# A change to a kernel

A Trainium2 kernel in raw Bass. Each change is traced through the code before it is run; then its result is given, and at the end why.

## The inputs

From the reference program:

~~~python
kernel_name = 'mk_flamingo_gated_d1_seqx_r4_1c551d'
~~~

The reference program's inputs, by name, type and shape:

~~~text
x: float32 [32, 128, 256]
ctx_768: float32 [32, 128, 192]
g_xattn: float32 [1]
g_ffn: float32 [1]
L0_xattn_Wq: float32 [256, 1024]
L0_xattn_Wk: float32 [192, 1024]
L0_xattn_Wv: float32 [192, 1024]
L0_xattn_Wo: float32 [1024, 256]
L0_xattn_bo: float32 [256]
L0_ffn_gate_w: float32 [8, 256]
L0_ffn_fc1_w: float32 [8, 1024, 256]
L0_ffn_fc1_b: float32 [8, 1, 1024]
L0_ffn_fc2_w: float32 [8, 1024, 256]
L0_ffn_fc2_b: float32 [8, 1, 256]
~~~

## The kernel

This version passes the check below. Parts that the changes do not touch are left out, as marked.

~~~python
import concourse.bass as bass
from concourse import mybir
from contextlib import ExitStack
P = 128
B, S, D, DE = 32, 128, 256, 192
HEADS, DH = 16, 64
INNER = HEADS * DH
E, H = 8, 1024
N = B * S
CAP = 2 * ((N + E - 1) // E)
EPS = 1e-5
SCALE = 1.0 / 8.0
GB = 4
NG = B // GB
TOK = GB * S
NP = HEADS // 2
DK = D // P
HALF = INNER // 2
R2 = DE - P
HK = H // P
NHI = E * CAP // P
EH = CAP // P
PAD = 1
BIG = 65536.0
V_AHEAD = 2
def pass_gate(eng, sem):
    eng.sem_inc(sem, 1)
class Steps:
    def __init__(self, eng, sem):
        self.eng, self.sem, self.base, self.n = eng, sem, 0, 0
    def mark(self, ins):
        ins.then_inc(self.sem, 1)
        self.n += 1
        return self.n
    def after(self, n=None):
        self.eng.wait_ge(self.sem, self.base + (self.n if n is None else n))
    def enter(self, base):
        self.base, self.n = base, 0
MISC_PREV = {1: ["O0", "O1"], 2: ["XA", "XB"], 3: ["LG"], 4: ["PR"], 7: ["T0", "T1"]}
def jobs_of(has_prev, has_next):
    out = []
    for j in range(NP):
        out += [("Q", j), ("K", j)]
        if has_next or j < NP - V_AHEAD:
            out += [("V", j)]
        if has_next and j == NP - 1:
            out += [("FA", 0), ("FB", 0)]
        if has_prev:
            out += [(m, 0) for m in MISC_PREV.get(j, [])]
    return out
def gated_block(nc, x, ctxT, g_x, g_f, wq, wk, wv, wo, bo, gateT, fc1T, fc1b, fc2, fc2b, out):
    f32 = mybir.dt.float32
    xn2_dram = nc.dram_tensor("xn2_rows", [N + PAD, D], f32, kind="Internal").ap()
    x_v = x.rearrange("b p d -> p b d")
    out_v = out.rearrange("b p d -> p b d")
    out_rows = out.rearrange("b p d -> (b p) d")
    xn2_v = xn2_dram[0:N, :].rearrange("(b p) d -> p b d", p=P)
    with ExitStack() as keep:
        def sem(name):
            return keep.enter_context(nc.semaphore(name))
        table = keep.enter_context(nc.sbuf_tensor("table", [P, 2, 2, NHI], f32))
        running = keep.enter_context(nc.sbuf_tensor("running", [P, 2, GB + 1, E], f32))
        tanh_g = keep.enter_context(nc.sbuf_tensor("tanh_g", [P, 2], f32))
        ident = keep.enter_context(nc.sbuf_tensor("ident", [P, P], f32))
        w1_raw = keep.enter_context(nc.sbuf_tensor("w1_raw", [P, DK, H], f32))
        w2_raw = keep.enter_context(nc.sbuf_tensor("w2_raw", [P, HK, D], f32))
        w1_split = [keep.enter_context(nc.sbuf_tensor(f"w1_split{n}", [P, DK, H], mybir.dt.float32r)) for n in range(2)]
        w2_split = [keep.enter_context(nc.sbuf_tensor(f"w2_split{n}", [P, HK, D], mybir.dt.float32r)) for n in range(2)]
        keep2 = keep.enter_context(nc.sbuf_tensor("keep2", [P, E, EH], f32))
        shared = (keep2, table, running, tanh_g, ident, w1_raw, w2_raw, w1_split, w2_split)
        with ExitStack() as ctx:
            attention(nc, ctx, sem, x_v, out_v, xn2_v, xn2_dram, ctxT, g_x, g_f, wq, wk, wv, wo, bo, gateT, fc1T, fc2, shared)
        with ExitStack() as ctx:
            experts(nc, ctx, sem, out_rows, xn2_dram, fc1T, fc1b, fc2, fc2b, shared)
def keep_warm(nc, bank, lhsT, rhs, count):
    for _ in range(count):
        nc.tensor.matmul(bank[:, 0:rhs.shape[-1]], lhsT, rhs, start=True, stop=True)
def load_expert(sp, fc1T, fc2, e, w1_raw, w2_raw, done_sem):
    sp.dma_start(w1_raw[:, :, :], fc1T[bass.ds(e, 1), :, :].rearrange("o (k p) h -> p (o k) h", p=P)).then_inc(done_sem, 16)
    sp.dma_start(w2_raw[:, :, :], fc2[bass.ds(e, 1), :, :].rearrange("o (k p) d -> p (o k) d", p=P)).then_inc(done_sem, 16)
def attention(nc, ctx, sem, x_v, out_v, xn2_v, xn2_dram, ctxT, g_x, g_f, wq, wk, wv, wo, bo, gateT, fc1T, fc2, shared):
    f32, f32r, i32, u32 = mybir.dt.float32, mybir.dt.float32r, mybir.dt.int32, mybir.dt.uint32
    ALU, ACT, AX = mybir.AluOpType, mybir.ActivationFunctionType, mybir.AxisListType.X
    def sb(name, shape, dt=f32):
        return ctx.enter_context(nc.sbuf_tensor(name, shape, dt))
    keep2, table, running, tanh_g, ident, w1_raw, w2_raw, w1_split, w2_split = shared
    (wq_h, wq_l), (wo_h, wo_l) = w1_split, w2_split
    wk_h, wk_l, wk_d = (sb(n, [P, INNER], f32r) for n in ("wk_h", "wk_l", "wk_d"))
    wk_e = sb("wk_e", [R2, INNER], f32r)
    wv_h, wv_l, wv_d = (sb(n, [P, INNER], f32r) for n in ("wv_h", "wv_l", "wv_d"))
    wv_e = sb("wv_e", [R2, INNER], f32r)
    v_sb = sb("v_sb", [P, 2, GB, HALF])
    xT_h, xT_l = sb("xT_h", [P, DK, TOK], f32r), sb("xT_l", [P, DK, TOK], f32r)
    cv_h, cv_l, cv_d = (sb(n, [P, TOK], f32r) for n in ("cv_h", "cv_l", "cv_d"))
    ck_h, ck_l, ck_d = (sb(n, [P, TOK], f32r) for n in ("ck_h", "ck_l", "ck_d"))
    c_raw = sb("c_raw", [P, 2, TOK])
    c_tmp = sb("c_tmp", [P, TOK], f32r)
    work = sb("work", [P, 2 * 1024])
    probs = [work[:, 0:1024].rearrange("p (s k) -> p s k", s=8), sb("probs_odd", [P, 2 * GB, P])]
    xn2T = work[:, 1024:2048].rearrange("p (k t) -> p k t", k=DK)
    onehot_lo = work[:, 1024:2048].rearrange("p (s k) -> p s k", s=8)
    rows = sb("rows", [P, 4, GB, D])
    xn, xr, x1, xn2 = (rows[:, n] for n in range(4))
    flat_rows = rows.rearrange("p a b d -> p a (b d)")
    wv_raw, wk_raw = [work[:, 0:INNER], flat_rows[:, 1]], [flat_rows[:, 2], flat_rows[:, 3]]
    hi_vals = rows[:, 3].rearrange("p b (two c) -> p (b two) c", two=2)
    q_sb, k_sb = sb("q_sb", [P, TOK]), sb("k_sb", [P, TOK])
    pT = sb("pT", [P, 2, 2, TOK])
    aT_h, aT_l = sb("aT_h", [P, NP, TOK], f32r), sb("aT_l", [P, NP, TOK], f32r)
    tri, ones, iota = (sb(n, [P, P]) for n in ("tri", "ones", "iota"))
    bias_o = sb("bias_o", [P, D])
    gate_sb = sb("gate_sb", [P, DK, E])
    zrow = sb("zrow", [PAD, D])
    stats1, mv1, rstd1 = sb("stats1", [P, GB, 6]), sb("mv1", [P, GB, 2]), sb("rstd1", [P, GB])
    stats2, mv2, rstd2 = sb("stats2", [P, GB, 6]), sb("mv2", [P, GB, 2]), sb("rstd2", [P, GB])
    var1, var2, mhalf = sb("var1", [P, GB]), sb("var2", [P, GB]), sb("mhalf", [P, GB])
    negmax = sb("negmax", [P, 2, 8])
    sums = sb("sums", [P, 2, 8])
    rsum = sb("rsum", [P, 8])
    logits, top, topi = sb("logits", [P, GB, E]), sb("top", [P, GB, E]), sb("topi", [P, GB, E], u32)
    choice = sb("choice", [P, 2, GB])
    mask = sb("mask", [P, 2, GB, E])
    gates, gdiff, gexp, gden = sb("gates", [P, 2, GB]), sb("gdiff", [P, GB]), sb("gexp", [P, GB]), sb("gden", [P, GB])
    place, loc, late, slot = sb("place", [P, 2, GB, E]), sb("loc", [P, 2, GB]), sb("late", [P, 2, GB]), sb("slot", [P, 2, GB])
    ranks = sb("ranks", [P, 2 * 2 * GB * E])
    sloti, hl_i = sb("sloti", [P, 2, GB], i32), sb("hl_i", [P, 2, 2, GB], i32)
    hl = sb("hl", [P, 2, 2, GB])
    token = sb("token", [P, GB])
    rank = sb("rank", [P, E, EH])
    lower_half = sb("lower_half", [P, 1])
    def ps(name):
        return ctx.enter_context(nc.psum_tensor(name, [P, TOK], f32))
    proj = [ps("proj0"), ps("proj1")]
    score = [ps("score0"), ps("score1")]
    probT = [ps("probT0"), ps("probT1")]
    av = [ps("av0"), ps("av1")]
    (
        s_consts, s_wo_in, s_c_in, s_x_in, s_xr_in, s_small_in, s_zeros_out, s_w_hi,
        s_w_lo, s_tanh, s_bias_o, s_zrow, s_q_ready, s_k_ready, s_v_ready, s_s_ready, s_pt_ready,
        s_av_ready, s_o_ready, s_xt_ready, s_lg_ready, s_pr_ready, s_tb_ready, s_f_ready, s_at_hi,
        s_f_hi, s_q_done, s_k_done, s_v_done, s_pt_done0, s_pt_done1, s_at_split, s_f_split, s_negmax,
# ... lines 142 to 156 left out
    def done(job, g):
        kind, j = job
        return {
            "Q": (s_q_done, 8 * g + j + 1), "K": (s_k_done, 8 * g + j + 1), "V": (s_v_done, 8 * g + j + V_AHEAD + 1),
            "O0": (s_o_done, 2 * g - 1), "O1": (s_o_done, 2 * g), "XA": (s_xa_done, g), "XB": (s_xb_done, g),
            "LG": (s_lg_done, g), "PR": (s_pr_done, g), "T0": (s_tb_done, 2 * g + 1), "T1": (s_tb_done, 2 * g + 2),
            "FA": (s_f_split, 2 * g + 3), "FB": (s_f_split, 2 * g + 4),
        }[kind]
    def bank_of(job, jobs):
        return proj[jobs.index(job) % 2]
    def onehots(engine, j, batches=range(GB)):
        for b in batches:
            n = j * GB + b
            engine.tensor_scalar(onehot_lo[:, n, :], iota[:, :], hl[:, 1, j, b:b + 1], None, ALU.is_equal)
            engine.tensor_scalar(hi_vals[:, n, 0:NHI], iota[:, 0:NHI], hl[:, 0, j, b:b + 1],
                                 token[:, b:b + 1], ALU.is_equal, ALU.mult)
            last = engine.tensor_scalar(hi_vals[:, n, NHI:2 * NHI], iota[:, 0:NHI], hl[:, 0, j, b:b + 1],
                                        gates[:, j, b:b + 1], ALU.is_equal, ALU.mult)
        return last
    block = ctx.enter_context(nc.Block())
    @block.sync
    def _(sp):
        def load_x(g, dst, done_sem):
            sp.dma_start(rows[:, dst], x_v[:, bass.ds(g * GB, GB), :]).then_inc(done_sem, 16)
        def load_ctx(g):
            cols = bass.ds(g * TOK, TOK)
            sp.dma_start(c_raw[:, 0, :], ctxT[0:P, cols]).then_inc(s_c_in, 16)
            sp.dma_start(c_raw[0:R2, 1, :], ctxT[P:DE, cols]).then_inc(s_c_in, 16)
            sp.dma_start(c_raw[R2:P, 1, :], ctxT[P:DE, cols]).then_inc(s_c_in, 16)
        load_x(0, 0, s_x_in)
        load_ctx(0)
        def load_kv(w, dst, half, done_sem):
            cols = slice(half * HALF, (half + 1) * HALF)
            sp.dma_start(dst[:, 0:HALF], w[0:P, cols]).then_inc(done_sem, 16)
            sp.dma_start(dst[0:R2, HALF:INNER], w[P:DE, cols]).then_inc(done_sem, 16)
            sp.dma_start(dst[R2:P, HALF:INNER], w[P:DE, cols]).then_inc(done_sem, 16)
        for half in range(2):
            cols = slice(half * HALF, (half + 1) * HALF)
            load_kv(wv, wv_raw[half], half, s_wv_in[half])
            sp.dma_start(w1_raw[:, :, cols], wq[:, cols].rearrange("(k p) n -> p k n", p=P)).then_inc(s_wq_in[half], 16)
            load_kv(wk, wk_raw[half], half, s_wk_in[half])
        for k, (src, n) in enumerate(((g_x, 0), (g_f, 1))):
            sp.dma_start(tanh_g[:, n:n + 1], src.rearrange("(o n) -> o n", o=1).to_broadcast([P, 1])).then_inc(s_small_in, 16)
        sp.dma_start(bias_o[:, :], bo.rearrange("(o n) -> o n", o=1).to_broadcast([P, D])).then_inc(s_small_in, 16)
        sp.dma_start(gate_sb[:, :, :], gateT.rearrange("(k p) e -> p k e", p=P)).then_inc(s_small_in, 16)
        sp.dma_start(w2_raw[:, :, :], wo.rearrange("(j p) n -> p j n", p=P)).then_inc(s_wo_in, 16)
        sp.wait_ge(s_zrow, 1)
        sp.dma_start(xn2_dram[N:N + PAD, :], zrow[:, :]).then_inc(s_zeros_out, 16)
        def iteration(g, nxt, has_prev):
            if nxt is not None:
                sp.wait_ge(s_f_ready, 2 * g + 2)
                load_x(nxt, 0, s_x_in)
                sp.wait_ge(s_cv_ready, g + 1)
                load_ctx(nxt)
            if has_prev:
                if not isinstance(g, int) or g > 1:
                    sp.wait_ge(s_o_done, 2 * g - 2)
                load_x(g - 1, 1, s_xr_in)
                store(g - 1, g)
        def store(g, whole):
            sp.wait_ge(s_stats2, whole)
            sp.dma_start(out_v[:, bass.ds(g * GB, GB), :], x1).then_inc(s_x1_out, 16)
            sp.wait_ge(s_xn2_ready, whole)
            sp.dma_start(xn2_v[:, bass.ds(g * GB, GB), :], xn2).then_inc(s_xn2_out, 16)
        iteration(0, 1, False)
        sp.wait_ge(s_w_lo, 2)
        sp.wait_ge(s_w_rest, 4)
        load_expert(sp, fc1T, fc2, 0, w1_raw, w2_raw, s_e0_in)
        iteration(1, 2, True)
        with sp.Fori(2, NG - 1) as g:
            iteration(g, g + 1, True)
        iteration(NG - 1, None, True)
        sp.wait_ge(s_o_done, 2 * NG - 2)
        load_x(NG - 1, 1, s_xr_in)
        store(NG - 1, NG + 1)
        sp.wait_ge(s_x1_out, 16 * NG)
        sp.wait_ge(s_xn2_out, 16 * NG)
        sp.wait_ge(s_zeros_out, 16)
        sp.wait_ge(s_x_in, 16 * NG)
        sp.wait_ge(s_c_in, 48 * NG)
    @block.gpsimd
    def _(pool):
        me = Steps(pool, s_pool_self)
        me.mark(nc.gpsimd.memset(ident[:, :], 0.0))
        me.mark(nc.gpsimd.memset(tri[:, :], 1.0))
        nc.gpsimd.memset(ones[:, :], 1.0)
        me.mark(nc.gpsimd.memset(lower_half[:, :], 0.0))
        nc.gpsimd.memset(mhalf[:, :], -0.5)
        nc.gpsimd.memset(running[:, :, :, :], 0.0)
        me.mark(nc.gpsimd.memset(table[:, :, :, :], 0.0))
        nc.gpsimd.memset(zrow[:, :], 0.0).then_inc(s_zrow, 1)
        me.after()
        nc.gpsimd.affine_select(out=ident[:, :], in_=ident[:, :], compare_op=ALU.not_equal, fill=1.0, base=0,
                                pattern=[[-1, P]], channel_multiplier=1)
        nc.gpsimd.affine_select(out=tri[:, :], in_=tri[:, :], compare_op=ALU.is_gt, fill=0.0, base=0,
                                pattern=[[1, P]], channel_multiplier=-1)
        nc.gpsimd.affine_select(out=lower_half[:, :], in_=lower_half[:, :], compare_op=ALU.is_ge, fill=1.0, base=R2 - 1,
                                pattern=[[0, 1]], channel_multiplier=-1)
        nc.gpsimd.iota(iota[:, :], pattern=[[1, P]], base=0, channel_multiplier=0, allow_small_or_imprecise_dtypes=True)
        nc.gpsimd.iota(rank[:, :, :], pattern=[[0, E], [P, EH]], base=0, channel_multiplier=1,
                       allow_small_or_imprecise_dtypes=True)
        nc.gpsimd.memset(table[:, 0, 0, :], float(N))
        me.mark(nc.gpsimd.iota(token[:, :], pattern=[[P, GB]], base=-N, channel_multiplier=1,
                               allow_small_or_imprecise_dtypes=True))
        me.after()
        pool.sem_inc(s_token, 1)
        pool.sem_inc(s_consts, 1)
        def copy(out_, in_):
            return nc.gpsimd.tensor_scalar(out_, in_, 1.0, 0.0, ALU.mult, ALU.add)
        def rstd(var_mv, var, r, ready, value, out_sem, b=slice(0, GB)):
            pool.wait_ge(ready, value)
            pass_gate(pool, s_pool_gate)
            me.mark(nc.gpsimd.tensor_scalar(var[:, b], var_mv[:, b, 1], EPS, None, ALU.add))
            me.after()
            nc.gpsimd.tensor_tensor(r[:, b], var[:, b], mhalf[:, b], ALU.pow).then_inc(out_sem, 1)
        def split_cv(n):
            pool.wait_ge(s_c_in, 48 * (n + 1))
            pass_gate(pool, s_pool_gate)
            if isinstance(n, int) and n == 0:
                pool.wait_ge(s_c0_hi, 1)
            else:
                copy(cv_h[:, :], c_raw[:, 0, :])
                me.mark(copy(c_tmp[:, :], c_raw[:, 1, :]))
                me.after()
            nc.gpsimd.tensor_tensor(cv_l[:, :], c_raw[:, 0, :], cv_h[:, :].bitcast(f32), ALU.subtract)
            me.mark(nc.gpsimd.tensor_scalar(c_tmp[:, :], c_tmp[:, :].bitcast(f32), lower_half[:, 0:1], 0.0, ALU.mult, ALU.add))
            me.after()
            nc.gpsimd.tensor_tensor(cv_d[:, :], c_raw[:, 1, :], c_tmp[:, :].bitcast(f32),
                                    ALU.subtract).then_inc(s_cv_ready, 1)
        def copy_ck():
            pass_gate(pool, s_pool_gate)
            copy(ck_h[:, :], cv_h[:, :].bitcast(f32))
            copy(ck_l[:, :], cv_l[:, :].bitcast(f32))
            copy(ck_d[:, :], cv_d[:, :].bitcast(f32)).then_inc(s_ck_ready, 1)
        rstd(mv1, var1, rstd1, s_stats1, 1, s_rstd1)
        split_cv(0)
        pool.wait_ge(s_cv_ready, 1)
        copy_ck()
        def split(pieces):
            for h, l, full, r in pieces:
                me.mark(copy(h, full))
            me.after()
            for h, l, full, r in pieces:
                last = nc.gpsimd.tensor_tensor(l, full[0:r], h[0:r].bitcast(f32), ALU.subtract)
            last.then_inc(s_w_rest, 1)
        cols = slice(HALF, INNER)
        pool.wait_ge(s_wv_in[1], 48)
        split([(wv_h[:, cols], wv_l[:, cols], wv_raw[1][:, 0:HALF], P), (wv_d[:, cols], wv_e[:, cols], wv_raw[1][:, HALF:INNER], R2)])
        pool.wait_ge(s_wq_in[1], 16)
        split([(wq_h[:, k, cols], wq_l[:, k, cols], w1_raw[:, k, cols], P) for k in range(DK)])
        pool.wait_ge(s_wk_in[1], 48)
        split([(wk_h[:, cols], wk_l[:, cols], wk_raw[1][:, 0:HALF], P), (wk_d[:, cols], wk_e[:, cols], wk_raw[1][:, HALF:INNER], R2)])
        pool.wait_ge(s_wo_in, 16)
        split([(wo_h[:, j, :], wo_l[:, j, :], w2_raw[:, j, :], P) for j in range(NP)])
        def add_bias(g):
            pool.wait_ge(s_xr_in, 16 * g)
            pool.wait_ge(s_bias_o, 1)
            for b in range(GB):
                last = nc.gpsimd.tensor_tensor(xr[:, b, :], xr[:, b, :], bias_o[:, :], ALU.add)
            last.then_inc(s_xr_ready, 1)
        def iteration(g, has_prev, has_next):
            if has_prev:
                add_bias(g)
                rstd(mv2, var2, rstd2, s_stats2, g, s_rstd2)
            if has_next:
                rstd(mv1, var1, rstd1, s_stats1, g + 2, s_rstd1)
                pool.wait_ge(s_v_ready, 8 * g + 8)
                split_cv(g + 1)
            if has_prev:
                pool.wait_ge(s_slot_ready, g)
                pool.wait_ge(s_xn2_out, 16 * g)
                pool.wait_ge(s_token, g)
                pass_gate(pool, s_pool_gate)
                onehots(nc.gpsimd, 0).then_inc(s_onehot0, 1)
                if has_next:
                    onehots(nc.gpsimd, 1, (0, 1, 2)).then_inc(s_onehot1, 1)
                pool.wait_ge(s_onehot0, g)
                pool.wait_ge(s_onehot1, g)
                pool.wait_ge(s_onehot_last, g)
                pass_gate(pool, s_pool_gate)
                nc.gpsimd.tensor_scalar(token[:, :], token[:, :], float(TOK), None, ALU.add).then_inc(s_token, 1)
            if has_next:
                pool.wait_ge(s_k_ready, 8 * g + 8)
                pool.wait_ge(s_cv_ready, g + 2)
                copy_ck()
        def finish():
            add_bias(NG)
            pool.wait_ge(s_e0_hi, 1)
            nc.gpsimd.tensor_tensor(wq_l[:, :, :], w1_raw[:, :, :], wq_h[:, :, :].bitcast(f32), ALU.subtract).then_inc(s_e0_lo, 1)
            for half in range(2):
                rstd(mv2, var2, rstd2, s_stats2, NG + half, s_rstd2, slice(2 * half, 2 * half + 2))
            pool.wait_ge(s_e0_hi, 2)
            nc.gpsimd.tensor_tensor(wo_l[:, :, :], w2_raw[:, :, :], wo_h[:, :, :].bitcast(f32), ALU.subtract).then_inc(s_e0_lo, 1)
            pool.wait_ge(s_slot_ready, NG)
            pool.wait_ge(s_xn2_out, 16 * NG)
            onehots(nc.gpsimd, 1, (2, 3)).then_inc(s_onehot_last, 1)
        pool.wait_ge(s_consts, 1)
        iteration(0, False, True)
        start = me.n
        per = 4
        with pool.Fori(1, NG - 1) as g:
            me.enter((g - 1) * per + start)
            iteration(g, True, True)
            assert me.n == per, me.n
        me.enter(start + (NG - 2) * per)
        iteration(NG - 1, True, False)
        finish()
    @block.tensor
    def _(pe):
        mm = nc.tensor.matmul
        pe.wait_ge(s_consts, 1)
        def take_bank(job, jobs, g):
            n = jobs.index(job)
            if n >= 2:
                pe.wait_ge(*done(jobs[n - 2], g))
            elif isinstance(g, int) and g == 0:
                pe.wait_ge(s_v_done, 1 + n)
            else:
                pe.wait_ge(s_tb_done, 2 * g - 1 + n)
            return proj[n % 2]
        def values(bank, b, half):
            cols, keys = slice(half * HALF, (half + 1) * HALF), slice(b * P, (b + 1) * P)
            mm(bank[:, :], cv_h[:, keys], wv_h[:, cols], start=True, stop=False)
            mm(bank[:, :], cv_h[:, keys], wv_l[:, cols], start=False, stop=False)
            mm(bank[:, :], cv_l[:, keys], wv_h[:, cols], start=False, stop=False)
            mm(bank[:, :], cv_d[:, keys], wv_d[:, cols], start=False, stop=False)
            mm(bank[:, :], cv_d[0:R2, keys], wv_e[:, cols], start=False, stop=True).then_inc(s_v_ready, 1)
        def front(bank, k):
            for b in range(GB):
                last = nc.tensor.transpose(bank[:, b * P:(b + 1) * P], xn[:, b, k * P:(k + 1) * P], ident[:, :])
            last.then_inc(s_f_ready, 1)
        def transpose_probs(u, j):
            for hh in range(2):
                pe.wait_ge(s_p_ready, 2 * u + hh + 1)
                if not isinstance(u, int) or u > 0:
                    pe.wait_ge((s_pt_done0, s_pt_done1)[hh], u)
                for b in range(GB):
                    last = nc.tensor.transpose(probT[hh][:, b * P:(b + 1) * P], probs[j % 2][:, hh * GB + b, :], ident[:, :])
                last.then_inc(s_pt_ready, 1)
        def weigh_values(u, j, v_needed):
            pe.wait_ge(s_v_done, v_needed)
            if not isinstance(u, int) or u > 1:
                pe.wait_ge(s_at_split, u - 1)
            pe.wait_ge(s_pt_done0, u + 1)
            pe.wait_ge(s_pt_done1, u + 1)
            for b in range(GB):
                for hh in range(2):
                    cols = slice((j % 4) * P + hh * DH, (j % 4) * P + (hh + 1) * DH)
                    last = mm(av[j % 2][hh * DH:(hh + 1) * DH, b * P:(b + 1) * P], v_sb[:, j // 4, b, cols],
                              pT[:, j % 2, hh, b * P:(b + 1) * P], start=True, stop=True)
            last.then_inc(s_av_ready, 1)
        def scores(u):
            pe.wait_ge(s_q_done, u + 1)
            pe.wait_ge(s_k_done, u + 1)
            if not isinstance(u, int) or u > 0:
                pe.wait_ge(s_exp, 2 * u)
            for b in range(GB):
                for hh in range(2):
                    r, t = slice(hh * DH, (hh + 1) * DH), slice(b * P, (b + 1) * P)
                    last = mm(score[hh][:, t], q_sb[r, t], k_sb[r, t], start=True, stop=True)
                    if b == GB - 1:
                        last.then_inc(s_s_ready, 1)
        def project_out(bank, g, b0):
            pe.wait_ge(s_w_rest, 4)
            pe.wait_ge(s_at_split, 8 * g - 1)
            for i in range(2):
                o, t = bank[:, i * D:(i + 1) * D], slice((b0 + i) * P, (b0 + i + 1) * P)
                for j in range(NP):
                    if i == 0 and j == NP - 1:
                        pe.wait_ge(s_at_split, 8 * g)
                    mm(o, aT_h[:, j, t], wo_h[:, j, :], start=(j == 0), stop=False)
                    mm(o, aT_h[:, j, t], wo_l[:, j, :], start=False, stop=False)
                    last = mm(o, aT_l[:, j, t], wo_h[:, j, :], start=False, stop=(j == NP - 1))
            last.then_inc(s_o_ready, 1)
        def misc(kind, bank, g):
# ... lines 432 to 447 left out
            elif kind == "PR":
                pe.wait_ge(s_mask_ready, g)
                flat = mask[:, :, :, :].rearrange("p j b e -> p (j b e)")
                mm(bank[:, 0:64], tri[:, :], flat, start=True, stop=True)
                mm(bank[:, 64:128], ones[:, :], flat, start=True, stop=True).then_inc(s_pr_ready, 1)
            elif kind in ("T0", "T1"):
                j = int(kind[1])
                pe.wait_ge((s_onehot0, s_onehot1)[j], g)
                if j == 1:
                    pe.wait_ge(s_onehot_last, g)
                for b in range(GB):
                    last = mm(bank[:, 0:2 * NHI], onehot_lo[:, j * GB + b, :], hi_vals[:, j * GB + b, :],
                              start=(b == 0), stop=(b == GB - 1))
                last.then_inc(s_tb_ready, 1)
            else:
                if kind == "FA":
                    pe.wait_ge(s_xn_ready, g + 2)
                front(bank, 0 if kind == "FA" else 1)
        keep_warm(nc, av[1], ident[:, :], ident[:, :], 16)
        pe.wait_ge(s_xn_ready, 1)
        for k in range(DK):
            front(proj[k], k)
        pe.wait_ge(s_w_lo, 1)
        pe.wait_ge(s_cv_ready, 1)
        for b in range(V_AHEAD):
            pe.wait_ge(s_f_split, b + 1)
            values(proj[b % 2], b, 0)
        def iteration(g, has_prev, has_next):
            jobs = jobs_of(has_prev, has_next)
            for j in range(NP):
                u = 8 * g + j
                bank = take_bank(("Q", j), jobs, g)
                if j == 0:
                    pe.wait_ge(s_f_split, 2 * g + 2)
                    pe.wait_ge(s_w_lo, 2)
                if j == NP // 2:
                    pe.wait_ge(s_w_rest, 3)
                c = slice(j * P, (j + 1) * P)
                for k in range(DK):
                    mm(bank[:, :], wq_h[:, k, c], xT_h[:, k, :], start=(k == 0), stop=False)
                    mm(bank[:, :], wq_h[:, k, c], xT_l[:, k, :], start=False, stop=False)
                    last = mm(bank[:, :], wq_l[:, k, c], xT_h[:, k, :], start=False, stop=(k == DK - 1))
                last.then_inc(s_q_ready, 1)
                bank = take_bank(("K", j), jobs, g)
                if j == 0:
                    pe.wait_ge(s_ck_ready, g + 1)
                    pe.wait_ge(s_w_lo, 3)
                mm(bank[:, :], wk_h[:, c], ck_h[:, :], start=True, stop=False)
                mm(bank[:, :], wk_h[:, c], ck_l[:, :], start=False, stop=False)
                mm(bank[:, :], wk_l[:, c], ck_h[:, :], start=False, stop=False)
                mm(bank[:, :], wk_d[:, c], ck_d[:, :], start=False, stop=False)
                mm(bank[:, :], wk_e[:, c], ck_d[0:R2, :], start=False, stop=True).then_inc(s_k_ready, 1)
                if ("V", j) in jobs:
                    bank = take_bank(("V", j), jobs, g)
                    n = (j + V_AHEAD) % NP
                    if n == 0:
                        pe.wait_ge(s_cv_ready, g + 2)
                    if n == GB:
                        pe.wait_ge(s_w_rest, 1)
                    values(bank, n % GB, n // GB)
                scores(u)
                if has_next and j == NP - 1:
                    misc("FA", take_bank(("FA", 0), jobs, g), g)
                    misc("FB", take_bank(("FB", 0), jobs, g), g)
                if has_prev or j > 0:
                    transpose_probs(u - 1, (j - 1) % NP)
                todo = MISC_PREV.get(j, []) if has_prev else []
                if todo == ["XA", "XB"]:
                    misc("XA", take_bank(("XA", 0), jobs, g), g)
                    todo = ["XB"]
                if has_prev or j > 1:
                    jp = (j - 2) % NP
                    v_needed = 8 * g + (0 if j < 2 else 4 if jp < 4 else 8)
                    weigh_values(u - 2, jp, v_needed)
                for kind in todo:
                    misc(kind, take_bank((kind, 0), jobs, g), g)
        def wait_warm(count):
            keep_warm(nc, av[1], wk_h[:, 0:P], wk_h[:, 0:TOK], count)
        def finish():
            u = 8 * NG
            transpose_probs(u - 1, NP - 1)
            weigh_values(u - 2, NP - 2, u)
            weigh_values(u - 1, NP - 1, u)
            for half in range(2):
                pe.wait_ge(s_tb_done, 2 * NG - 1 + half)
                project_out(proj[half], NG, 2 * half)
            for half in range(2):
                pe.wait_ge(s_xn2_ready, NG + half)
                pe.wait_ge(s_exp, 16 * NG)
                for k in range(DK):
                    for b in range(2):
                        last = nc.tensor.transpose(score[half][:, (2 * k + b) * P:(2 * k + b + 1) * P],
                                                   xn2[:, 2 * half + b, k * P:(k + 1) * P], ident[:, :])
                last.then_inc(s_xt_ready, 1)
                if half == 0:
                    pe.wait_ge(s_at_split, 8 * NG)
                wait_warm(3)
                pe.wait_ge(s_xa_done, NG + half)
                pe.wait_ge((s_pt_done0, s_pt_done1)[half], 8 * NG)
# ... lines 547 to 554 left out
            for half in range(2):
                pe.wait_ge(s_o_done, 2 * NG - 1 + half)
                misc(f"T{half}", proj[half], NG)
        iteration(0, False, True)
        with pe.Fori(1, NG - 1) as g:
            iteration(g, True, True)
        iteration(NG - 1, True, False)
        finish()
    @block.scalar
    def _(act):
        def high(out_, in_, scale=1.0):
            return nc.scalar.activation(out_, in_, ACT.Copy, scale=scale)
# ... lines 567 to 569 left out
        act.wait_ge(s_wv_in[0], 48)
        high(wv_h[:, 0:HALF], wv_raw[0][:, 0:HALF])
        high(wv_d[:, 0:HALF], wv_raw[0][:, HALF:INNER]).then_inc(s_w_hi, 1)
        for k in range(DK):
            act.wait_ge(s_f_ready, k + 1)
            high(xT_h[:, k, :], proj[k][:, :]).then_inc(s_f_hi, 1)
        act.wait_ge(s_wq_in[0], 16)
        high(wq_h[:, :, 0:HALF], w1_raw[:, :, 0:HALF]).then_inc(s_w_hi, 1)
        act.wait_ge(s_wk_in[0], 48)
        high(wk_h[:, 0:HALF], wk_raw[0][:, 0:HALF])
        high(wk_d[:, 0:HALF], wk_raw[0][:, HALF:INNER]).then_inc(s_w_hi, 1)
        act.wait_ge(s_small_in, 64)
        nc.scalar.activation(tanh_g[:, :], tanh_g[:, :], ACT.Tanh).then_inc(s_tanh, 1)
        def attention_high(u, j):
            act.wait_ge(s_av_ready, u + 1)
            high(aT_h[:, j % NP, :], av[j % 2][:, :]).then_inc(s_at_hi, 1)
        def iteration(g, has_prev, has_next):
            jobs = jobs_of(has_prev, has_next)
            for j in range(NP):
                u = 8 * g + j
                act.wait_ge(s_q_ready, u + 1)
                high(q_sb[:, :], bank_of(("Q", j), jobs)[:, :], SCALE).then_inc(s_q_done, 1)
                act.wait_ge(s_k_ready, u + 1)
                high(k_sb[:, :], bank_of(("K", j), jobs)[:, :]).then_inc(s_k_done, 1)
                if j > 2 or (has_prev and j < 2):
# ... lines 595 to 608 left out
                    last.then_inc(s_exp, 1)
                    if hh == 0 and has_prev and j == 2:
                        act.wait_ge(s_xt_ready, 2 * g - 1)
                        high(xn2T[:, 0, :], bank_of(("XA", 0), jobs)[:, :]).then_inc(s_xa_done, 1)
                    if hh == 0 and has_prev and j == 1:
                        attention_high(u - 2, j - 2)
        def finish():
            for n in range(3, 0, -1):
                attention_high(8 * NG - n, -n)
            act.wait_ge(s_e0_in, 32)
            high(wq_h[:, :, :], w1_raw[:, :, :]).then_inc(s_e0_hi, 1)
            for half in range(2):
                act.wait_ge(s_xt_ready, 2 * (NG - 1) + 1 + half)
                high(xn2T[:, :, half * 2 * P:(half + 1) * 2 * P],
                     score[half][:, :].rearrange("p (k t) -> p k t", k=DK)).then_inc(s_xa_done, 1)
                if half == 0:
                    act.wait_ge(s_o_ready, 2 * NG)
                    high(wo_h[:, :, :], w2_raw[:, :, :]).then_inc(s_e0_hi, 1)
            act.wait_ge(s_gdiff, NG)
            nc.scalar.activation(gexp[:, :], gdiff[:, :], ACT.Exp).then_inc(s_gexp, 1)
        iteration(0, False, True)
        with act.Fori(1, NG - 1) as g:
            iteration(g, True, True)
        iteration(NG - 1, True, False)
        finish()
    @block.vector
    def _(dve):
        me = Steps(dve, s_dve_self)
        V = nc.vector
        def low(out_, full, high_):
            return V.tensor_tensor(out_, full, high_.bitcast(f32), ALU.subtract)
        def row_stats(src, st, batches):
            for b in batches:
                last = me.mark(V.bn_stats(st[:, b, :], src[:, b, :]))
            return last
        def stats(src, st, mv, out_sem):
            whole_stats(row_stats(src, st, range(GB)), st, mv, out_sem)
        def whole_stats(n, st, mv, out_sem, batches=range(GB)):
            me.after(n)
            pass_gate(dve, s_dve_gate)
            for b in batches:
                last = V.bn_aggr(mv[:, b, :], st[:, b, :])
            last.then_inc(out_sem, 1)
        def normalise(dst, src, mv, r, out_sem, batches=range(GB)):
            for b in batches:
                last = V.tensor_scalar(dst[:, b, :], src[:, b, :], mv[:, b, 0:1], r[:, b:b + 1], ALU.subtract, ALU.mult)
            last.then_inc(out_sem, 1)
        dve.wait_ge(s_x_in, 16)
        stats(xn, stats1, mv1, s_stats1)
        dve.wait_ge(s_rstd1, 1)
        normalise(xn, xn, mv1, rstd1, s_xn_ready)
        def low_kv(raw, l, h, d, e):
            low(l[:, 0:HALF], raw[:, 0:HALF], h[:, 0:HALF])
            low(e[:, 0:HALF], raw[0:R2, HALF:INNER], d[0:R2, 0:HALF]).then_inc(s_w_lo, 1)
        def first_values(b):
            dve.wait_ge(s_v_ready, b + 1)
            V.tensor_copy(v_sb[:, 0, b, :], proj[b % 2][:, :]).then_inc(s_v_done, 1)
        dve.wait_ge(s_w_hi, 1)
        low_kv(wv_raw[0], wv_l, wv_h, wv_d, wv_e)
        for k in range(DK):
            dve.wait_ge(s_f_hi, k + 1)
            low(xT_l[:, k, :], proj[k][:, :], xT_h[:, k, :]).then_inc(s_f_split, 1)
        dve.wait_ge(s_w_hi, 2)
        low(wq_l[:, :, 0:HALF], w1_raw[:, :, 0:HALF], wq_h[:, :, 0:HALF]).then_inc(s_w_lo, 1)
        first_values(0)
        dve.wait_ge(s_w_hi, 3)
        low_kv(wk_raw[0], wk_l, wk_h, wk_d, wk_e)
        first_values(1)
        dve.wait_ge(s_tanh, 1)
        V.tensor_scalar(bias_o[:, :], bias_o[:, :], tanh_g[:, 0:1], None, ALU.mult).then_inc(s_bias_o, 1)
        def route_masks(g):
            pass_gate(dve, s_dve_gate)
            for b in range(GB):
                n = me.mark(V.max(top[:, b, :], logits[:, b, :]))
            me.after(n)
            n = me.mark(V.tensor_tensor(gdiff[:, :], top[:, :, 1], top[:, :, 0], ALU.subtract))
            for b in range(GB):
                n = me.mark(V.max_index(topi[:, b, :], top[:, b, :], logits[:, b, :]))
            me.after(n)
            n = me.mark(V.tensor_copy(choice[:, :, :], topi[:, :, 0:2].rearrange("p b j -> p j b")))
            me.after(n)
            dve.sem_inc(s_gdiff, 1)
            V.tensor_tensor(mask[:, :, :, :].rearrange("p j b e -> p (j b) e"),
                            iota[:, 0:E].unsqueeze(1).to_broadcast([P, 2 * GB, E]),
                            choice[:, :, :].rearrange("p j b -> p (j b)").unsqueeze(2).to_broadcast([P, 2 * GB, E]),
                            ALU.is_equal).then_inc(s_mask_ready, 1)
        def route_counts(g):
            dve.wait_ge(s_gexp, g)
            n = me.mark(V.tensor_scalar(gden[:, :], gexp[:, :], 1.0, None, ALU.add))
            me.after(n)
            n = me.mark(V.reciprocal(gates[:, 0, :], gden[:, :]))
            me.after(n)
            me.mark(V.tensor_tensor(gates[:, 1, :], gexp[:, :], gates[:, 0, :], ALU.mult))
            n = me.mark(V.tensor_copy(running[:, :, 0, :], running[:, :, GB, :]))
            me.after(n)
            dve.wait_ge(s_pr_done, g)
            pr = ranks[:, :].rearrange("p (w j b e) -> p w j b e", w=2, j=2, b=GB)
            for b in range(GB):
                n = me.mark(V.tensor_tensor(running[:, :, b + 1, :], pr[:, 1, :, b, :], running[:, :, b, :], ALU.add))
                me.after(n)
        def route_slots():
# ... lines 710 to 719 left out
            n = me.mark(V.tensor_tensor(slot[:, 0, :], slot[:, 0, :], loc[:, 0, :], ALU.add))
            n = me.mark(V.tensor_tensor(slot[:, 1, :], slot[:, 1, :], loc[:, 1, :], ALU.subtract))
            me.after(n)
            n = me.mark(V.tensor_tensor(sloti[:, :, :], slot[:, :, :], late[:, :, :], ALU.add))
# ... lines 724 to 728 left out
        def small_out(g, j, jobs):
            if j == 3:
                dve.wait_ge(s_lg_ready, g)
                V.tensor_copy(logits[:, :, :], bank_of(("LG", 0), jobs)[:, 0:GB * E].rearrange(
                    "p (b e) -> p b e", b=GB)).then_inc(s_lg_done, 1)
            if j == 4:
                dve.wait_ge(s_pr_ready, g)
                V.tensor_copy(ranks[:, :], bank_of(("PR", 0), jobs)[:, 0:4 * GB * E]).then_inc(s_pr_done, 1)
        def attention_low(u, j):
            dve.wait_ge(s_at_hi, u + 1)
            low(aT_l[:, j % NP, :], av[j % 2][:, :], aT_h[:, j % NP, :]).then_inc(s_at_split, 1)
        def probs_out(u, j):
            for hh, pt_done in enumerate((s_pt_done0, s_pt_done1)):
                dve.wait_ge(s_pt_ready, 2 * u + 1 + hh)
                V.tensor_copy(pT[:, j % 2, hh, :], probT[hh][:, :]).then_inc(pt_done, 1)
        def residual_start(g):
            dve.wait_ge(s_xr_ready, g)
            if not isinstance(g, int) or g > 1:
                dve.wait_ge(s_x1_out, 16 * g - 16)
        def residual(g, bank, n):
            dve.wait_ge(s_o_ready, 2 * g - 1 + n)
            V.scalar_tensor_tensor(out=x1[:, 2 * n:2 * n + 2, :], in0=bank[:, :].rearrange("p (b d) -> p b d", b=2),
                                   scalar=tanh_g[:, 0:1], in1=xr[:, 2 * n:2 * n + 2, :], op0=ALU.mult,
                                   op1=ALU.add).then_inc(s_o_done, 1)
            dve.wait_ge(s_o_done, 2 * g - 1 + n)
            return row_stats(x1, stats2, (2 * n, 2 * n + 1))
        def iteration(g, has_prev, has_next):
            jobs = jobs_of(has_prev, has_next)
            for j in range(NP):
                u = 8 * g + j
                if ("V", j) in jobs:
                    n = (j + V_AHEAD) % NP
                    dve.wait_ge(s_v_ready, u + V_AHEAD + 1)
                    if n == 0 or (n == GB and has_prev):
                        dve.wait_ge(s_av_ready, u - 2)
                    V.tensor_copy(v_sb[:, n // GB, n % GB, :], bank_of(("V", j), jobs)[:, :]).then_inc(s_v_done, 1)
# ... lines 765 to 769 left out
                for hh in range(2):
                    dve.wait_ge(s_s_ready, 2 * u + 1 + hh)
                    V.tensor_reduce(negmax[:, j % 2, hh * GB:(hh + 1) * GB],
                                    score[hh][:, :].rearrange("p (i k) -> p i k", i=GB), axis=AX, op=ALU.max,
                                    negate=True).then_inc(s_negmax, 1)
                if has_next and j == NP - 1:
                    for k in range(DK):
                        dve.wait_ge(s_f_hi, 2 * g + 3 + k)
                        low(xT_l[:, k, :], bank_of(("FA" if k == 0 else "FB", 0), jobs)[:, :], xT_h[:, k, :]).then_inc(
                            s_f_split, 1)
                if has_prev or j > 0:
# ... lines 781 to 830 left out
        def finish():
# ... lines 832 to 861 left out
            for n in range(2):
                dve.wait_ge(s_tb_ready, 2 * NG - 1 + n)
                V.tensor_tensor(table[:, n], proj[n][:, 0:2 * NHI].rearrange("p (w h) -> p w h", w=2), table[:, n],
                                ALU.add).then_inc(s_tb_done, 1)
        iteration(0, False, True)
        start, per = me.n, 53
        with dve.Fori(1, NG - 1) as g:
            me.enter((g - 1) * per + start)
            iteration(g, True, True)
            assert me.n == per, me.n
        me.enter(start + (NG - 2) * per)
        iteration(NG - 1, True, False)
        finish()
def experts(nc, ctx, sem, out_rows, xn2_dram, fc1T, fc1b, fc2, fc2b, shared):
    f32, f32r, i32, u32 = mybir.dt.float32, mybir.dt.float32r, mybir.dt.int32, mybir.dt.uint32
    ALU, ACT, AX = mybir.AluOpType, mybir.ActivationFunctionType, mybir.AxisListType.X
    def sb(name, shape, dt=f32):
        return ctx.enter_context(nc.sbuf_tensor(name, shape, dt))
# ... lines 880 to 890 left out
    NCOL = NHI + EH
# ... lines 892 to 895 left out
    def ps(name):
        return ctx.enter_context(nc.psum_tensor(name, [P, TOK], f32))
# ... lines 898 to 900 left out
    (
        s_index, s_w_in, s_w_hi, s_w_lo, s_b_in0, s_b_in1, s_gather0, s_gather1,
        s_rt_ready, s_rt_hi, s_rt_split, s_up_ready, s_hid, s_hid_hi, s_hid_split, s_down_ready, s_eo_raw,
        s_eo_raw2, s_eo_ready, s_scatter0, s_scatter1, s_index_e, s_index_pad, s_dve_self, s_pool_gate,
# ... lines 905 to 913 left out
    EB = 2
    TURNS = E // EB
    @block.sync
    def _(sp):
        def load_bias(e, par):
            sp.dma_start(b1[par][:, :], fc1b[bass.ds(e, 1), :, :].rearrange("o p m -> p (o m)")).then_inc(biases[par], 16)
            sp.dma_start(b2[par][:, :], fc2b[bass.ds(e, 1), 0, :].to_broadcast([P, D])).then_inc(biases[par], 16)
        def step(e, nxt, par, first=False):
            if not first:
                sp.wait_ge(s_w_lo, e)
            for half in range(2):
                sp.wait_ge(gathers[half], 16 * GB * (e + 1))
            load_expert(sp, fc1T, fc2, nxt, w1_raw, w2_raw, s_w_in)
            if not first:
                sp.wait_ge(s_eo_raw2, 2 * e)
            load_bias(nxt, 1 - par)
        load_bias(0, 0)
        step(0, 1, 0, True)
        step(1, 2, 1)
        with sp.Fori(1, TURNS - 1) as t:
# ... lines 934 to 943 left out
    def _(pool):
        def columns(e, par):
            nc.gpsimd.tensor_copy(index_e[par][:, :], index[:, bass.ds(e * EH, EH)]).then_inc(s_index_e, 1)
        def gather(columns_, half):
            pass_gate(pool, s_pool_gate)
            for i in range(GB):
                pool.indirect_dma_start(
                    out=rows[half][:, i, :], out_offset=None, in_=xn2_dram[:, :],
                    in_offset=bass.IndirectOffsetOnAxis(ap=columns_[:, half * GB + i:half * GB + i + 1], axis=0),
                    bounds_check=N + PAD - 1, oob_is_err=False).then_inc(gathers[half], 16)
        def scatter(n, e, par, half):
            if half == 0 and not (isinstance(e, int) and e == 0):
                for done in scatters:
                    pool.wait_ge(done, 16 * GB * e)
            for i in range(GB):
                pool.wait_ge(s_eo_ready, GB * n + i + 1)
                pass_gate(pool, s_pool_gate)
                pool.indirect_dma_start(
                    out=out_rows[:, :], out_offset=bass.IndirectOffsetOnAxis(
                        ap=index_e[par][:, half * GB + i:half * GB + i + 1], axis=0),
                    in_=eo[half][:, i, :], in_offset=None, bounds_check=N - 1, oob_is_err=False,
                    compute_op=ALU.add).then_inc(scatters[half], 16)
        def split_low(e, par):
            pool.wait_ge(s_w_hi, 2 * e - 1)
            for k in range(DK):
                nc.gpsimd.tensor_tensor(w1_l[par][:, k, :], w1_raw[:, k, :], w1_h[par][:, k, :].bitcast(f32), ALU.subtract)
            pool.wait_ge(s_w_hi, 2 * e)
            nc.gpsimd.tensor_tensor(w2_l[par][:, :, :], w2_raw[:, :, :], w2_h[par][:, :, :].bitcast(f32),
                                    ALU.subtract).then_inc(s_w_lo, 1)
        nc.gpsimd.memset(index[:, NHI:NCOL], N).then_inc(s_index_pad, 1)
        pool.wait_ge(s_index, 1)
# ... lines 975 to 1001 left out
    def _(pe):
        mm = nc.tensor.matmul
        def transpose_rows(gathered, half):
            pe.wait_ge(gathers[half], gathered)
            for k in range(DK):
                for b in range(GB):
                    last = nc.tensor.transpose(rT[k][:, b * P:(b + 1) * P], rows[half][:, b, k * P:(k + 1) * P], ident[:, :])
                last.then_inc(s_rt_ready, 1)
        def group(n, e, par, half):
            for m in range(HK):
                if not (isinstance(n, int) and n == 0 and m < 2):
                    pe.wait_ge(s_hid, 8 * n + m - 1)
                if m == 0:
                    pe.wait_ge(s_rt_split, 2 * n + 2)
                    if not (isinstance(e, int) and e == 0):
                        pe.wait_ge(s_w_lo, e)
                c = slice(m * P, (m + 1) * P)
                for k in range(DK):
# ... lines 1020 to 1036 left out
        def wait_warm(count):
            keep_warm(nc, down[0], w1_h[0][:, 0, 0:P], w1_h[0][:, 0, 0:TOK], count)
# ... lines 1039 to 1048 left out
        def split_high(e, par):
            act.wait_ge(s_w_in, 32 * e)
            nc.scalar.activation(w1_h[par][:, :, :], w1_raw[:, :, :], ACT.Copy).then_inc(s_w_hi, 1)
            nc.scalar.activation(w2_h[par][:, :, :], w2_raw[:, :, :], ACT.Copy).then_inc(s_w_hi, 1)
        def high_rows(n):
            for k in range(DK):
                act.wait_ge(s_rt_ready, 2 * n + k + 1)
                nc.scalar.activation(rT_h[:, k, :], rT[k][:, :], ACT.Copy).then_inc(s_rt_hi, 1)
# ... lines 1057 to 1080 left out
    def _(dve):
        me = Steps(dve, s_dve_self)
        V = nc.vector
# ... lines 1084 to 1091 left out
        def low_rows(n):
            for k in range(DK):
                dve.wait_ge(s_rt_hi, 2 * n + k + 1)
                V.tensor_tensor(rT_l[:, k, :], rT[k][:, :], rT_h[:, k, :].bitcast(f32), ALU.subtract).then_inc(s_rt_split, 1)
        def group(n, e, par, half):
            if half == 0:
                dve.wait_ge(biases[par], 16 * (e - par) + 32)
                V.tensor_copy(gate_e[par][:, :], gate[:, bass.ds(e * EH, EH)])
            for m in range(HK):
# ... lines 1101 to 1103 left out
                V.tensor_tensor(hid_l[:, m, :], hid[m % 2][:, :], hid_h[:, m, :].bitcast(f32),
                                ALU.subtract).then_inc(s_hid_split, 1)
            low_rows(n + 1)
            for i in range(GB):
# ... lines 1108 to 1119 left out
def kernel(**inputs):
# ... lines 1121 to 1140 left out
    args = [nc.dram_tensor(k, v.shape, _mybir.dt.from_np(v.dtype), kind="ExternalInput").ap() for k, v in arrays.items()]
    out = nc.dram_tensor("out_dram", (B, S, D), _mybir.dt.float32, kind="ExternalOutput").ap()
# ... lines 1143 to 1146 left out
~~~

## The check

Each version is built for the chip and then run in the instruction-level simulator with its race detector on. The run must end, and the outputs must be finite and agree with the reference within bounds. A version can fail by a data race, a semaphore race, a deadlock, NaN or inf, wrong values, a read of memory that it has not written, or a refusal by the build. The simulator fills memory that was never written with NaN and refuses most reads of bytes that still belong to an earlier tile.

## Change 1, to the kernel above

~~~diff
--- before.py
+++ after.py
@@ -86,9 +86,9 @@
     keep2, table, running, tanh_g, ident, w1_raw, w2_raw, w1_split, w2_split = shared
     (wq_h, wq_l), (wo_h, wo_l) = w1_split, w2_split
     wk_h, wk_l, wk_d = (sb(n, [P, INNER], f32r) for n in ("wk_h", "wk_l", "wk_d"))
-    wk_e = sb("wk_e", [R2, INNER], f32r)
+    wk_e = sb("wk_e", [P, INNER], f32r)
     wv_h, wv_l, wv_d = (sb(n, [P, INNER], f32r) for n in ("wv_h", "wv_l", "wv_d"))
-    wv_e = sb("wv_e", [R2, INNER], f32r)
+    wv_e = sb("wv_e", [P, INNER], f32r)
     v_sb = sb("v_sb", [P, 2, GB, HALF])
     xT_h, xT_l = sb("xT_h", [P, DK, TOK], f32r), sb("xT_l", [P, DK, TOK], f32r)
     cv_h, cv_l, cv_d = (sb(n, [P, TOK], f32r) for n in ("cv_h", "cv_l", "cv_d"))
@@ -297,7 +297,7 @@
                 me.mark(copy(h, full))
             me.after()
             for h, l, full, r in pieces:
-                last = nc.gpsimd.tensor_tensor(l, full[0:r], h[0:r].bitcast(f32), ALU.subtract)
+                last = nc.gpsimd.tensor_tensor(l[0:r], full[0:r], h[0:r].bitcast(f32), ALU.subtract)
             last.then_inc(s_w_rest, 1)
         cols = slice(HALF, INNER)
         pool.wait_ge(s_wv_in[1], 48)
@@ -380,7 +380,7 @@
             mm(bank[:, :], cv_h[:, keys], wv_l[:, cols], start=False, stop=False)
             mm(bank[:, :], cv_l[:, keys], wv_h[:, cols], start=False, stop=False)
             mm(bank[:, :], cv_d[:, keys], wv_d[:, cols], start=False, stop=False)
-            mm(bank[:, :], cv_d[0:R2, keys], wv_e[:, cols], start=False, stop=True).then_inc(s_v_ready, 1)
+            mm(bank[:, :], cv_d[:, keys], wv_e[:, cols], start=False, stop=True).then_inc(s_v_ready, 1)
         def front(bank, k):
             for b in range(GB):
                 last = nc.tensor.transpose(bank[:, b * P:(b + 1) * P], xn[:, b, k * P:(k + 1) * P], ident[:, :])
@@ -496,7 +496,7 @@
                 mm(bank[:, :], wk_h[:, c], ck_l[:, :], start=False, stop=False)
                 mm(bank[:, :], wk_l[:, c], ck_h[:, :], start=False, stop=False)
                 mm(bank[:, :], wk_d[:, c], ck_d[:, :], start=False, stop=False)
-                mm(bank[:, :], wk_e[:, c], ck_d[0:R2, :], start=False, stop=True).then_inc(s_k_ready, 1)
+                mm(bank[:, :], wk_e[:, c], ck_d[:, :], start=False, stop=True).then_inc(s_k_ready, 1)
                 if ("V", j) in jobs:
                     bank = take_bank(("V", j), jobs, g)
                     n = (j + V_AHEAD) % NP
@@ -653,13 +653,15 @@
             for b in batches:
                 last = V.tensor_scalar(dst[:, b, :], src[:, b, :], mv[:, b, 0:1], r[:, b:b + 1], ALU.subtract, ALU.mult)
             last.then_inc(out_sem, 1)
+        for e in (wv_e, wk_e):
+            V.memset(e[R2:P, :].bitcast(f32), 0.0)
         dve.wait_ge(s_x_in, 16)
         stats(xn, stats1, mv1, s_stats1)
         dve.wait_ge(s_rstd1, 1)
         normalise(xn, xn, mv1, rstd1, s_xn_ready)
         def low_kv(raw, l, h, d, e):
             low(l[:, 0:HALF], raw[:, 0:HALF], h[:, 0:HALF])
-            low(e[:, 0:HALF], raw[0:R2, HALF:INNER], d[0:R2, 0:HALF]).then_inc(s_w_lo, 1)
+            low(e[0:R2, 0:HALF], raw[0:R2, HALF:INNER], d[0:R2, 0:HALF]).then_inc(s_w_lo, 1)
         def first_values(b):
             dve.wait_ge(s_v_ready, b + 1)
             V.tensor_copy(v_sb[:, 0, b, :], proj[b % 2][:, :]).then_inc(s_v_done, 1)
~~~

### Trace

1. The diff, hunk by hunk.
 - Hunk 1: `wk_e` and `wv_e` go from [64, 1024] to [128, 1024] float32r.
 - Hunk 2: in the pool's `split`, the output becomes `l[0:r]`.
 - Hunk 3: the last matmul of `values` contracts `cv_d[:, keys]` with `wv_e[:, cols]` over 128 partitions instead of 64.
 - Hunk 4: the K projection does the same with `wk_e[:, c]` and `ck_d[:, :]`.
 - Hunk 5: two vector memsets of `e[R2:P, :].bitcast(f32)` come before `dve.wait_ge(s_x_in, 16)`, and `low_kv` writes `e[0:R2, 0:HALF]`.
 - No semaphore, PSUM bank or count changes.

2. Space. A row of `wk_e` is 1024 * 4 = 4096 bytes per partition. The Trainium skill's SBUF page gives the partition as the leading axis, and an SBUF tensor of fewer rows still takes its byte range across all 128 partitions. The free size stays 4096, so neither tensor grows in per-partition bytes and every later address stays put.

3. Hunk 2 shapes. The pieces are of two kinds.
 - With r = 128: `wv_l[:, cols]` [128, 512], `wq_l[:, k, cols]` [128, 512], `wo_l[:, j, :]` [128, 256]. For these `l[0:128]` is the whole view.
 - With r = 64: `(wv_d[:, cols], wv_e[:, cols], wv_raw[1][:, HALF:INNER], R2)`. The output is `wv_e[0:64, 512:1024]`, the input is `full[0:64]` of 512 columns, and the other input is `h[0:64]` of 512 columns.
 All three operands are [64, 512] and start at partition 0. Without the new slice the output would have had 128 rows against 64, so the slice is needed and is there. The `wk_e` piece has the same form.

4. Hunk 5, `low_kv`. The output `e[0:R2, 0:HALF]` is [64, 512]; the inputs are `raw[0:R2, HALF:INNER]` and `d[0:R2, 0:HALF]`, both [64, 512] from partition 0. Both calls, for V and for K, pass the tensors themselves, so a two-index slice is valid. It is still the instruction that carries `.then_inc(s_w_lo, 1)`, so s_w_lo runs 1 (V), 2 (wq), 3 (K) as before.

5. Who writes each byte of the widened tensors before the first read? For `wv_e`:
 - rows 0..63, columns 0..511: `low_kv` on Vector;
 - rows 0..63, columns 512..1023: pool `split`;
 - rows 64..127, columns 0..1023: the memset.
 The rectangles are disjoint and cover the tensor. `wk_e` is the same. The memset uses `:` on the free axis, so the second half that the pool otherwise owns is zeroed too. No row or column is left as NaN.

6. Is the memset ordered before the PE reads?
 - The prologue runs `pe.wait_ge(s_w_lo, 1)`, then `values(proj[0], 0, 0)`, which reads `wv_e[:, 0:512]`.
 - s_w_lo reaches 1 on a Vector instruction issued after the memsets, after the self-waits in `stats` and after `dve.wait_ge(s_w_hi, 1)`.
 - The skill's tensor-engine page makes the Vector queue strict FIFO. Its Vector page says a following operation starts only once the pipe has emptied, but warns that this is no visibility fence for an immediately following dependent read. Here the reader is another engine, after a later instruction's completion increment.
 - Between the memset and that increment stand four `bn_stats`, four `bn_aggr`, four normalising operations and `low(l...)`; it is PE's wait for that later instruction's completion increment, not their number, that keeps the unprotected tail of a writer from this reader.
 For K at g = 0, j = 0, `pe.wait_ge(s_w_lo, 3)` precedes the first read of `wk_e`. That closes it too.

7. The second half. At g = 0 the V job with n = 4 is j = 2: it waits `s_w_rest` 1, then `values(bank, 0, 1)` reads `wv_e[:, 512:1024]`. Rows 0..63 come from the pool's first split; rows 64..127 have been zero since before s_w_lo reached 1, which PE has already passed. K at j = 4 reads columns 512..639, after Q at j = 4 waited `s_w_rest` 3; the `wk_e` split is the third. In a middle trip (g = 3) and in the last (g = 7) nothing rewrites these weights, so the zeros stand. They are not in `w1_split` or `w2_split`, so the expert-0 preload does not touch them.

8. Does the pool write clash with the memset? `wv_e[0:64, 512:1024]` and `wv_e[64:128, :]` share no partition. Even a coarser view finds an order: the pool first passes `rstd(mv1, var1, rstd1, s_stats1, 1, s_rstd1)`, whose wait is met by a Vector instruction behind the memsets.

9. The values. `affine_select` on `lower_half` keeps 0.0 where 63 - p >= 0 and fills 1.0 elsewhere, so rows 0..63 hold 0 and rows 64..127 hold 1. `cv_d` is then the high part of the context rows in 0..63 and the low part in 64..127. The old last matmul added high context times low weight over rows 0..63. The new one adds rows 64..127: low context times 0.

10. Could those rows be NaN or unwritten, making 0 * NaN? `c_raw[R2:P, 1, :]` is loaded by the third DMA of `load_ctx`, and `split_cv` waits 48 * (n + 1). The final subtract writes `cv_d[:, :]` on all 128 rows, and the preceding matmul, `cv_d[:, keys]` with `wv_d[:, cols]`, reads all of them. `copy_ck` copies `ck_d[:, :]` whole. The factors are finite, so the products are zero and the sum is unchanged.

11. Reuse of the operands. The extra rows of `cv_d` are read under the same final matmul that raises s_v_ready, and the pool waits `s_v_ready` at 8g + 8 before rewriting `cv_*`. For `ck_d` it waits `s_k_ready` at 8g + 8. Both increments stay on the widened instructions, so no new overwrite window opens.

12. Legality. Stationary [128, 128] and moving [128, 512] starting at partition 0 give one bank of 512 fp32, as in the neighbouring matmul. For K, `wk_e[:, c]` is [128, 128] and `ck_d[:, :]` is [128, 512]. The flags still run start, middle, stop within one bank. The memset starts at partition 64 with 64 rows, fp32, SBUF, with no inputs, so neither the two-input quadrant hazard nor the PSUM write rule applies.

13. Is the `bitcast(f32)` memset a problem for a float32r matmul operand? Every other writer of the split tensors writes them as float32r, and this one writes fp32 zeros. The value 0.0 is exact under any rounding. Whether the builder insists that the producer's dtype be float32r is something the Trainium skill does not say, and no printed line shows it. This stays open as a residual build risk.

14. Step counts. The memsets are not marked through `me`, so `start = me.n` and `per = 53` are unaffected; the pool's `split` still marks the same copies. The name `e` in the new loop is rebound as a parameter in `low_kv`. The omitted part of Vector's `finish` is not needed for these buffers.

15. Weighing. No race, missing write, shape mismatch or altered sum was found. The riskiest new access is PE's read of rows 64..127 of `wv_e`, closed by `pe.wait_ge(s_w_lo, 1)` behind the full-width memset. What remains is the builder's view of fp32-written zeros under a float32r matmul. The forecast is a pass.

Verdict before the run: it passes the check (chance of passing: 71 in 100).

### Result

The version passed the check. It also gave the right result on a Trainium2 chip.

## Why change 1 passed

A near version failed with a data race:

~~~text
RaceCondition: Serialization hazard (Pool instruction with Q7 core 4 writing SBUF partitions 64-79 then Pool instruction with Q7 core 0 writing SBUF partitions 64-79): the earlier instruction is Pool instruction #11 and engine Pool is only synchronized with Pool instructions through #4 when the current instruction issues; two Q7 cores both reading, or both writing, the same 16 SBUF partitions at the same time can corrupt data and hang the Pool engine (seen on trn2 hardware). Make the Pool engine wait for the earlier instruction's completion before it issues the current one.
Earlier instruction:
[cut]
~~~

From that version to this one:

~~~diff
--- before.py
+++ after.py
@@ -246,6 +246,4 @@
         me.mark(nc.gpsimd.memset(table[:, :, :, :], 0.0))
         nc.gpsimd.memset(zrow[:, :], 0.0).then_inc(s_zrow, 1)
-        for e in (wv_e, wk_e):
-            nc.gpsimd.memset(e[R2:P, :].bitcast(f32), 0.0)
         me.after()
         nc.gpsimd.affine_select(out=ident[:, :], in_=ident[:, :], compare_op=ALU.not_equal, fill=1.0, base=0,
@@ -656,4 +654,6 @@
                 last = V.tensor_scalar(dst[:, b, :], src[:, b, :], mv[:, b, 0:1], r[:, b:b + 1], ALU.subtract, ALU.mult)
             last.then_inc(out_sem, 1)
+        for e in (wv_e, wk_e):
+            V.memset(e[R2:P, :].bitcast(f32), 0.0)
         dve.wait_ge(s_x_in, 16)
         stats(xn, stats1, mv1, s_stats1)
~~~

The widened matmuls read rows 64..127 of `wv_e` and `wk_e`, so those rows must be zeroed. The place most easily broken is which engine does it. Here it is Vector: `V.memset(e[R2:P, :].bitcast(f32), 0.0)`, ahead of the instruction that brings s_w_lo to 1, which PE waits for before its first `values`. The other factor, `cv_d` or `ck_d`, is written on all 128 rows.

In the near version Pool issued the same memset after its setup memsets and before `me.after()`. The deciding rule comes from the message: Pool must wait for an earlier instruction when two Q7 cores write the same 16 partitions. Cores count from the operand's start partition. A memset starting at partition 0 gives partitions 64-79 to core 4; one starting at R2 = 64 gives them to core 0. The later instruction is therefore the memset of `e[R2:P, :]`, the earlier likely `memset(table...)`; the message does not name the pair in the part shown. The tensors differ, but the rule concerns partitions. Pool was synchronized only through #4, not #11.

Moving the memset to Vector takes it off the Q7 cores. The printed Pool compute operands that remain, including `l[0:r]`, start at partition 0, so each partition keeps its core.

The trace in hindsight. Steps 5, 6 and 10 decided it: every byte is written, the zeros are ordered before PE, and the other factor is finite. Step 12 treats the start at partition 64 only for Vector's rules. Nothing asks how `l[0:r]` and the other Pool operands map to Q7 cores, the rule on which the near version fell. The pass settles step 13's open doubt only for this memset: the build accepts zeros that a memset writes through `bitcast(f32)` under a float32r matmul, and the chip run gave the right result. Step 14 set Vector's left-out `finish` aside without needing it.

To carry over. When a memset of a partition range that starts above 0 is added, check which engine issues it. On Pool, instructions with other start partitions can put different Q7 cores on the same 16 partitions; where both write, or both read, those partitions, they need a completion wait or an explicit drain between them.
